# A change to a kernel

A Trainium2 kernel in raw Bass. Each change is traced through the code before it is run; then its result is given, and at the end why.

## The inputs

From the reference program:

~~~python
kernel_name = 'mk_vit_tower_d2_tok_img768_r4_566277'
~~~

The reference program's inputs, by name, type and shape:

~~~text
x: float32 [32, 3, 96, 96]
L0_tok_W: float32 [192, 768]
L0_tok_b: float32 [192]
L0_attn_W_q: float32 [192, 192]
L0_attn_W_k: float32 [192, 192]
L0_attn_W_v: float32 [192, 192]
L0_ffn_input_ids: int32 [1, 512]
L0_ffn_gate_w: float32 [192, 8]
L0_ffn_gate_bias: float32 [8]
L0_ffn_w1: float32 [8, 192, 768]
L0_ffn_w2: float32 [8, 768, 192]
L0_ffn_w3: float32 [8, 192, 768]
L0_ffn_w1s: float32 [192, 768]
L0_ffn_w2s: float32 [768, 192]
L0_ffn_w3s: float32 [192, 768]
L1_attn_Wq: float32 [192, 192]
L1_attn_Wk: float32 [192, 192]
L1_attn_Wv: float32 [192, 192]
L1_attn_Wu: float32 [192, 192]
L1_attn_Wg: float32 [36, 192]
L1_attn_Wo: float32 [192, 192]
L1_attn_prior_mu: float32 [1, 1, 12, 16]
L1_attn_prior_log_tau: float32 [1, 1, 12, 1]
L1_ffn_shared_gate: float32 [192, 384]
L1_ffn_shared_up: float32 [192, 384]
L1_ffn_shared_down: float32 [384, 192]
L1_ffn_routed_gate: float32 [3, 192, 384]
L1_ffn_routed_up: float32 [3, 192, 384]
L1_ffn_routed_down: float32 [3, 384, 192]
L1_ffn_router_w: float32 [192, 3]
L1_ffn_routing_bias: float32 [3]
~~~

## The kernel

This version passes the check below. Parts that the changes do not touch are left out, as marked.

~~~python
from contextlib import ExitStack
import concourse.bass as bass
from concourse import mybir
F32 = mybir.dt.float32
F32R = mybir.dt.float32r
I32 = mybir.dt.int32
ALU = mybir.AluOpType
ACT = mybir.ActivationFunctionType
AX = mybir.AxisListType
IMAGES, CHANNELS, SIDE, PATCH = 32, 3, 96, 16
SEQ = (SIDE // PATCH) ** 2
TOK = IMAGES * SEQ
D = 192
P = 128
TILES = TOK // P
CH = 3
CHW = TOK // CH
PATCH_K = CHANNELS * PATCH * PATCH // P
GI = 3
GW = GI * SEQ
# ... lines 21 to 24 left out
HEADS = 12
HD = D // HEADS
# ... lines 27 to 32 left out
PICKS = 2
WT = 256
WORKS = (PICKS * TOK - E0) // WT + E0
SLOTS = WORKS * WT
FULL = -(-TOK // WT)
# ... lines 38 to 41 left out
LN_TILES = (((0, 4), (4, 7), (7, 9)),) + (((0, 3), (3, 6), (6, 9)),) * 3
LN_BANKS = (((5, 6), (7, 0), (1, 4)), ((4, 5), (4, 5), (7, 4)), ((0, 1), (6, 7), (0, 1)), ((4, 5), (4, 5), (7, 6)))
XW1 = D + 1
ZROWS = SLOTS // P // 4
SPARE = P * ZROWS
RING = (5, 6, 2)
# ... lines 48 to 53 stand in the diff
C_TRI = C_MASK + GW
C_COS = C_TRI + GW
C_SIN = C_COS + HD
C_T = C_SIN + HD
C_RT = C_T + 1
C_NRT = C_RT + 1
C_LOW = C_NRT + 1
# ... lines 61 to 64 left out
NCONST = C_WORK + WORKS
R_TOKB = 0
R_GB = R_TOKB + D
R_RB = R_GB + E0
R_MU = R_RB + E1P
R_TAU = R_MU + D
NROWS = R_TAU + HEADS
# ... lines 72 to 81 left out
OUTPUT = [(k, n, OUT_BANKS[i], next((OUT_ORDER[j] for j in range(i - 1, -1, -1) if OUT_BANKS[j] == OUT_BANKS[i]),
# ... lines 83 to 87 left out
        self.width = width
        self.fc = width // P
        self.cols = 4 * width + self.fc * D
        self.pieces = 4 + 2
MOE0, MOE1 = Moe(E0, F0), Moe(E1, F1)
class Steps:
    def __init__(self, eng, sem):
        self.eng, self.sem, self.n = eng, sem, 0
    def step(self, ins):
        ins.then_inc(self.sem, 1)
        self.n += 1
    def settle(self):
        self.eng.wait_ge(self.sem, self.n)
    def link(self, ins):
        self.step(ins)
        self.settle()
def tower(nc, patches, tokw, consts, rows, wa, l1w, wo, moe0w, moe0d, moe1w, xs, ys, out):
    xs = nc.dram_tensor("marked_rows", (SLOTS, XW1), F32, kind="Internal").ap()
    ys = ys.rearrange("w s d -> (w s) d")
    with ExitStack() as ctx:
# ... lines 108 to 118 left out
        const = sb("const", [P, NCONST])
        row = sb("row", [P, NROWS])
# ... lines 121 to 141 left out
        tau = sb("tau", [GW, HEADS])
        tmu = sb("tmu", [GW, D])
        tden = sb("tden", [GW, HEADS])
# ... lines 145 to 162 left out
        W0 = []
        with r1a:
            for b in range(2):
                W0.append(dict(
                    stage=sb(f"stage{b}", [P, 4 * F0], F32, r1a),
# ... lines 168 to 195 left out
        with r1b:
# ... lines 197 to 199 left out
            qkw = sb("qkw", [GW, 2, 2, 2, HEADS, SLOT], F32, r1b)
# ... lines 201 to 209 left out
            for b in range(2):
                W1.append(dict(
                    stage=sb(f"stage1{b}", [P, MOE1.cols], F32, r1b),
# ... lines 213 to 223 left out
        ld_stage = [sem(f"ld_stage{b}") for b in range(2)]
# ... lines 225 to 235 left out
        rt_z, rt_neg, rt_e, rt_u, rt_ln, rt_sp, rt_sc = (
            sem("rt_" + s) for s in ("z", "neg", "e", "u", "ln", "sp", "sc"))
# ... lines 238 to 240 left out
        ld_w2 = [sem(f"ld_w2{b}") for b in range(2)]
        ld_x = [sem(f"ld_x{b}") for b in range(4)]
        marked, copied, numbered = sem("marked"), sem("copied"), sem("numbered")
        st_y = [sem(f"st_y{b}") for b in range(2)]
# ... lines 245 to 250 left out
        (l1_proj, l1_out, l1_chain, l1_read, l1_s, l1_ex, l1_eg, l1_tau, l1_zero) = (
            sem("l1_" + s) for s in ("proj", "out", "chain", "read", "s", "ex", "eg", "tau", "zero"))
# ... lines 253 to 270 left out
        PBLK = [(2 * j, min(2 * j + 2, TILES)) for j in range(5)]
        @block.sync
        def _(sp):
            sp.dma_start(tokw_sb[:], tokw).then_inc(ld_tokw, 16)
            for j, (t0, t1) in enumerate(PBLK):
                a, b = t0 * P * PATCH_K, t1 * P * PATCH_K
                sp.dma_start(patch[:, a:b], patches[:, a:b]).then_inc(ld_patch[j], 16)
                if j == 0:
                    sp.dma_start(row[:], rows).then_inc(ld_row, 16)
                    sp.dma_start(const[:], consts).then_inc(ld_const, 16)
            sp.dma_start(W0[0]["stage"][:, 0:2 * NWA], wa).then_inc(ld_stage[0], 16)
            sp.dma_start(W0[1]["stage"][:, 0:2 * QKVG], l1w).then_inc(ld_stage[1], 16)
            sp.dma_start(wo_sb[:], wo).then_inc(ld_wo, 16)
            S = moe_sems[0]
            sp.wait_ge(split_lo, 2)
            sp.dma_start(W0[0]["stage"][:], moe0w[0]).then_inc(ld_stage[0], 16)
            sp.dma_start(W0[0]["down"].rearrange("p a b -> p (a b)"), moe0d[0]).then_inc(ld_w2[0], 16)
            sp.wait_ge(zero_set, 2)
            xz = xs.rearrange("(p j) d -> p (j d)", p=P)
            for j in range(4):
                sp.dma_start(xz[:, j * ZROWS * XW1:(j + 1) * ZROWS * XW1],
                             zero[:].rearrange("p r d -> p (r d)")).then_inc(zeroed, 16)
            sp.wait_ge(split_lo, 4)
            sp.wait_ge(r_eid, 1)
            experts = {}
# ... lines 296 to 307 stand in the diff
                if n > 4:
                    sp.wait_ge(x_T, n - 4)
                    sp.wait_ge(st_y[n % 2], 16 * (n - 4 + n % 2))
                rows = xs[(n - 1) * WT:n * WT, :].rearrange("(a p) d -> p a d", p=P)
                sp.dma_start(XR[n % 4][:, :, 0:D], rows[:, :, 0:D]).then_inc(ld_x[n % 4], 16)
                sp.dma_start(XR[n % 4][:, :, D:256 + 1], rows[:, :, P:XW1]).then_inc(ld_x[n % 4], 16)
            load_weights(1)
            load_down(1)
            load_weights(2)
            sp.wait_ge(scattered, 16 * PICKS * TILES)
            load_rows(1)
            load_rows(2)
# ... lines 320 to 328 stand in the diff
                for j in range(PICKS):
                    a = SPARE + j * TOK + c * CHW
                    sp.dma_start(G[:, 3 * c:3 * c + 3, j, :], ys[a:a + CHW, :].rearrange(
                        "(t p) d -> p t d", p=P)).then_inc(ld_g[c], 16)
            sp.wait_ge(ln_var, 3 * CH)
            for n in range(MOE1.works):
                if n >= 2:
                    sp.wait_ge(moe_sems[1]["w_lo"], MOE1.pieces * (n - 1))
                sp.dma_start(W1[n % 2]["stage"][:], moe1w[n]).then_inc(ld_stage1[n % 2], 16)
            last = (MOE1.works - 1) * TILES
            for c in range(CH):
                sp.wait_ge(moe_sems[1]["acc_done"], last + 3 * (c + 1))
                sp.dma_start(out.rearrange("(t p) d -> p t d", p=P)[:, 3 * c:3 * c + 3, :],
                             H[:, 3 * c:3 * c + 3, :]).then_inc(stored, 16)
            sp.wait_ge(stored, 16 * CH)
        def moe_pe(pe, m, W, A, S, n, odd, first, between={}):
            FC = m.fc
            def gate_up(c):
                if first:
                    pe.wait_ge(ln_lo, 20 + 2 * c)
                if c == 0:
                    pe.wait_ge(S["w_lo"], n * m.pieces + m.pieces)
                for fc in range(FC):
                    par = ((3 * odd + c) * FC + fc) % 2
                    if not (first and c == 0 and fc < 2):
                        pe.wait_ge(S["h_ready"], n * (3 * FC) + (c * FC + fc - 1))
# ... lines 355 to 360 left out
                    last.then_inc(S["gu_ready"], 1)
            def down(nn, o, c):
                q = (o * 3 + c) % 2
                pe.wait_ge(S["hl_ready"], nn * (3 * FC) + (c + 1) * FC)
                for t in range(3):
                    d = 9 * nn + 3 * c + t
                    if d >= 4:
                        pe.wait_ge(S["acc_done"], d - 3)
# ... lines 369 to 381 left out
                    last.then_inc(S["down_ready"], 1)
# ... lines 383 to 416 left out
        def moe_weights_act(act, m, W, S, L, n, odd, i, used, n_pairs):
            if i == 0:
                act.wait_ge(L[odd], n_pairs)
                if used is not None:
                    act.wait_ge(S["down_ready"], used)
            src, hi = split_hi_piece(m, W, odd, i)
            nc.scalar.activation(hi, src, ACT.Copy).then_inc(S["w_hi"], 1)
        def moe_weights_pool(pool, m, W, S, n, odd, pieces=None):
            for i in range(m.pieces) if pieces is None else pieces:
                if i or n:
                    pool.wait_ge(S["w_lo"], n * m.pieces + i)
                pool.wait_ge(S["w_hi"], n * m.pieces + (i + 1))
                src, hi, dst = split_lo_piece(m, W, odd, i)
                nc.gpsimd.tensor_tensor(dst, src, hi.bitcast(F32), ALU.subtract).then_inc(S["w_lo"], 1)
        def moe_act(act, m, W, A, S, L, n, odd, first, last, n_pairs, between={}):
            FC = m.fc
            for c in range(CH):
                for fc in range(FC):
                    par = ((3 * odd + c) * FC + fc) % 2
                    k1 = c * FC + fc + 1
                    act.wait_ge(S["gu_ready"], n * (3 * FC) + k1)
                    if not (first and k1 <= 2):
                        act.wait_ge(S["h_ready"], n * (3 * FC) + (k1 - 2))
                    nc.scalar.activation(A["s"][par][:], bank[par][:, 0:CHW], ACT.Silu).then_inc(S["silu_ready"], 1)
# ... lines 441 to 445 left out
                    if not last and 0 <= i < m.pieces:
                        used = n * 9 if not first else None
                        moe_weights_act(act, m, W, S, L, n + 1, 1 - odd, i, used, n_pairs)
        def moe_high(act, m, A, S, n, odd, k):
# ... lines 450 to 452 left out
            act.wait_ge(S["h_ready"], n * (3 * FC) + (k + 1))
# ... lines 454 to 461 left out
        def moe_acc(dve, m, S, n, c, weight):
            for t in range(3):
                tile = 3 * c + t
                dve.wait_ge(S["down_ready"], n * 9 + (tile + 1))
                if weight is None:
                    nc.vector.tensor_tensor(H[:, tile, :], bank[4 + (9 * n + tile) % 4][:, 0:D], H[:, tile, :],
                                            ALU.add).then_inc(S["acc_done"], 1)
                else:
                    dve.wait_ge(S["acc_done"], n * 9 + (tile - 8))
                    nc.vector.scalar_tensor_tensor(
                        out=H[:, tile, :], in0=bank[4 + (9 * n + tile) % 4][:, 0:D], scalar=weight(tile),
                        in1=H[:, tile, :], op0=ALU.mult, op1=ALU.add).then_inc(S["acc_done"], 1)
        def moe_dve(dve, m, A, S, n, odd, first, weight, before, between={}):
            FC = m.fc
            for c in range(CH):
                for fc in range(FC):
                    par = ((3 * odd + c) * FC + fc) % 2
                    k1 = c * FC + fc + 1
                    dve.wait_ge(S["gu_ready"], n * (3 * FC) + k1)
                    dve.wait_ge(S["silu_ready"], n * (3 * FC) + k1)
                    if not (first and k1 <= 2):
                        dve.wait_ge(S["hl_ready"], n * (3 * FC) + (k1 - 2))
                    nc.vector.tensor_tensor(A["hf"][par][:], bank[2 + par][:, 0:CHW], A["s"][par][:],
                                            ALU.mult).then_inc(S["h_ready"], 1)
                    if not (first and k1 == 1):
                        moe_low(dve, m, A, S, n, odd, k1 - 2)
                    if k1 in between:
                        between[k1]()
                if c == 0 and not first:
                    moe_acc(dve, m, S, n - 1, 2, before)
                elif c > 0:
# ... lines 493 to 498 stand in the diff
                xc = slice(c * CHW, (c + 1) * CHW)
                xpart = [X01h[:, xc], X01h[:, xc], X01l[:, xc], X2h[:, xc], X2l[:, xc]]
            else:
                h, l = XWh[n], XWl[n]
                xpart = [h[:, 0:WT], h[:, 0:WT], l[:, 0:WT], h[:, WT:2 * WT], l[:, WT:2 * WT]]
            return list(zip(xpart, ws))
        def gate_bank(fc, routed):
# ... lines 506 to 539 stand in the diff
                    if isinstance(n, int) and n == 1:
# ... lines 541 to 549 stand in the diff
        def e_rows(pe, n, at, loaded):
            pe.wait_ge(ld_x[at], loaded)
            if isinstance(n, int) and n == 1:
                pe.wait_ge(S0["acc_done"], 3)
            else:
                pe.wait_ge(x_lo, n - 1)
            for half in range(2):
                for t in range(WT // P):
# ... lines 558 to 568 stand in the diff
                                 ACT.Copy).then_inc(S0["w_hi"], 1)
        def e_split_low(engine, eng, n, par):
            for i in range(4):
                eng.wait_ge(S0["w_hi"], n * 4 + (i + 1))
                if i or not isinstance(n, int) or n:
                    eng.wait_ge(S0["w_lo"], n * 4 + i)
                mat, two = i // 2, i % 2
                src = W0[par]["stage"][:, (2 * mat + two) * F0:(2 * mat + two + 1) * F0]
                if two:
                    dst = W0[par]["t"][64:P, mat, :]
                    ins = engine.tensor_tensor(dst, src[64:P], dst.bitcast(F32), ALU.subtract)
                else:
# ... lines 581 to 592 stand in the diff
                    e_split_act(act, *following[:2], fc, *following[2:])
                if fc in between:
                    between[fc]()
            if rows is not None:
                e_rows_high(act, *rows)
        def e_rows_high(act, n, par, used):
            act.wait_ge(x_T, n)
# ... lines 600 to 623 stand in the diff
                e_rows_low(dve, *rows)
            if before is not None:
                before()
        def e_rows_low(dve, n, par):
# ... lines 628 to 636 stand in the diff
            if sent is not None:
                dve.wait_ge(st_y[par], sent)
            for t in range(WT // P):
                dve.wait_ge(S0["down_ready"], n * 2 + (8 + t))
                nc.vector.tensor_copy(YO[par][:, t, :], bank[e_bank(t)][:, 0:D]).then_inc(y_done, 1)
        @block.tensor
        def _(pe):
            def transposes(k, c):
# ... lines 645 to 647 left out
                t0, t1 = LN_TILES[k][c]
# ... lines 649 to 653 left out
            def embed(j, tiles):
                t0, t1 = PBLK[j]
# ... lines 656 to 766 left out
            e_gate_up(pe, 0, 0, 0, 0, range(1, 2))
# ... lines 768 to 774 left out
            router(3 * D, E0, range(6, 9), rt_z)
            e_gate_up(pe, 0, 0, 0, 0, range(2, FC0))
            pe.wait_ge(r_sel, 1)
            nc.tensor.matmul(bank[7][:, 0:(TILES + 1) * E0], const[:, C_ONE:C_ONE + P], selsum[:], start=True,
# ... lines 779 to 801 stand in the diff
            e_pe(4, 0, (1, 64), 32)
            with pe.Fori(0, (WORKS - 8) // 4, 1) as i:
                e_pe(i * 4 + 5, 1, (2, i * 32 + 64), i * 32 + 48)
                e_pe(i * 4 + 6, 0, (3, i * 32 + 64), i * 32 + 48)
                e_pe(i * 4 + 7, 1, (0, i * 32 + 64), i * 32 + 64)
                e_pe(i * 4 + 8, 0, (1, i * 32 + 96), i * 32 + 64)
# ... lines 808 to 814 stand in the diff
            def chain(i):
                kind, j = CHAIN[i]
# ... lines 817 to 822 stand in the diff
                    for g in range(g0, g1):
                        last = nc.tensor.matmul(bank[b][0:GW, (g - g0) * D:(g - g0 + 1) * D], tri,
                                                QK[:, g, 2 * D:3 * D], start=True, stop=True)
                    last.then_inc(l1_chain, 1)
# ... lines 827 to 847 left out
            for g in range(GROUPS):
# ... lines 849 to 853 left out
                pe.wait_ge(ln_lo, 12 + 2 * -(-min((g + 1) * GW, TOK) // CHW) if g != 6 else 18)
# ... lines 855 to 899 left out
            def head_out(i):
                kind, n, b, used = OUTPUT[i]
                if i == 0:
                    pe.wait_ge(l1_read, len(CHAIN))
                if used is not None:
                    pe.wait_ge({"t": l1_oTc, "f": l1_h}[used[0]], used[1] + 1)
# ... lines 906 to 951 left out
            for n in range(MOE1.works):
                down = moe_pe(pe, MOE1, W1, A1, S1, n, n % 2, n == 0,
# ... lines 954 to 956 left out
        def _(act):
# ... lines 958 to 961 left out
            def high(k, c):
                act.wait_ge(ln_xt, 3 * k + c + 1)
                t0, t1 = LN_TILES[k][c]
                for x, b in zip((X01h, X2h), LN_BANKS[k][c]):
                    nc.scalar.activation(x[:, t0 * P:t1 * P], bank[b][:, 0:(t1 - t0) * P], ACT.Copy).then_inc(ln_hi, 1)
            def split_weights(s, wh, w2, n):
                act.wait_ge(ld_stage[s], 16)
                nc.scalar.activation(wh[:], W0[s]["stage"][:, 0:n], ACT.Copy).then_inc(split_hi, 1)
                nc.scalar.activation(w2[:], W0[s]["stage"][:, n:2 * n], ACT.Copy).then_inc(split_hi, 1)
# ... lines 971 to 983 left out
            def exponents(b):
                g0, g1 = BATCHES[b]
                act.wait_ge(a0_shift, b + 1)
                nc.scalar.activation(Pm[:, g0:g1, :], Pm[:, g0:g1, :], ACT.Exp,
                                     scale=float(D) ** -0.5).then_inc(a0_exp, 1)
# ... lines 989 to 1013 left out
            for i in range(4):
                projected_qk(1, i)
            turned_out(0)
# ... lines 1017 to 1022 stand in the diff
                e_split_act(act, 0, 0, i, 32, None)
            for i in range(2):
                projected_v(1, i)
            exponents(2)
# ... lines 1027 to 1030 left out
            e_split_act(act, 0, 0, 3, 32, None)
# ... lines 1032 to 1038 left out
            def softplus():
                high(1, 2)
                for c in range(CH):
                    t0, t1 = LN_TILES[1][c]
                    act.wait_ge(ln_y, 3 + c + 1)
                    nc.scalar.activation(Y2[:, t0:t1, 0:D], Y[:, t0:t1, 0:D], ACT.Copy).then_inc(copied, 1)
                act.wait_ge(rt_neg, 1)
                nc.scalar.activation(rt[1][:], rt[1][:], ACT.Exp).then_inc(rt_e, 1)
                act.wait_ge(rt_u, 1)
                nc.scalar.activation(rt[3][:], rt[2][:], ACT.Ln).then_inc(rt_ln, 1)
# ... lines 1049 to 1072 stand in the diff
                    nc.scalar.activation(QK[:, g, half * L1H:(half + 1) * L1H],
                                         bank[(2 * g + half) % 6][0:GW, 0:L1H], ACT.Copy).then_inc(l1_out, 1)
            def exps(b):
                g0, g1 = BATCHES[b]
                act.wait_ge(l1_out, 2 * g1)
                nc.scalar.activation(EG[:, g0:g1, :], QK[:, g0:g1, 4 * D:QKVG], ACT.Exp, scale=-1.0).then_inc(l1_eg, 1)
                act.wait_ge(l1_read, CHAIN.index(("st", b)) + 1)
                cols = slice(g0 * GW, g1 * GW)
                nc.scalar.activation(sT[:, cols], sT[:, cols], ACT.Exp).then_inc(l1_ex, 1)
# ... lines 1082 to 1193 left out
        def _(pool):
# ... lines 1195 to 1201 left out
            for s, (st, wh, wl, w2, n) in enumerate(((0, WAh, WAl, WA2, NWA), (1, L1h, L1l, L12, QKVG))):
                stage = W0[st]["stage"]
                pool.wait_ge(split_hi, 2 * s + 1)
                pool.wait_ge(*((split_lo, 2 * s) if s else (pads, 4)))
                nc.gpsimd.tensor_tensor(wl[:], stage[:, 0:n], wh[:].bitcast(F32), ALU.subtract).then_inc(split_lo, 1)
# ... lines 1207 to 1214 left out
            pool.wait_ge(S0["w_lo"], 4)
# ... lines 1216 to 1221 left out
            for t in range(TILES):
                for j, rows in enumerate((Y, Y2)):
                    nc.gpsimd.indirect_dma_start(
                        out=xs, out_offset=bass.IndirectOffsetOnAxis(ap=idx[:, j, t:t + 1], axis=0),
                        in_=rows[:, t, 0:XW1], in_offset=None).then_inc(scattered, 16)
            pool.wait_ge(scattered, 16 * PICKS * TILES)
            e_split_low(nc.gpsimd, pool, 2, 0)
            def send_home(n):
                pool.wait_ge(x_T, n)
                for t in range(WT // P):
                    pool.wait_ge(y_done, n * 2 + (t - 1))
                    nc.gpsimd.indirect_dma_start(
                        out=ys, out_offset=bass.IndirectOffsetOnAxis(ap=XR[n % 4][:, t, 256:257].bitcast(I32), axis=0),
                        in_=YO[n % 2][:, t, :], in_offset=None).then_inc(st_y[n % 2], 16)
            for n in range(3, WORKS + 1):
                if n > 4:
                    pool.wait_ge(st_y[n % 2], 16 * (n - 4 + n % 2))
                e_split_low(nc.gpsimd, pool, n, n % 2)
# ... lines 1240 to 1247 stand in the diff
            pool.wait_ge(l1_zero, 1)
            def rotate(j):
                g0, g1 = PAIRS[j]
                n, hh = g1 - g0, HD // 2
                pool.wait_ge(l1_out, 2 * g1)
                src = QK[:, g0:g1, 0:2 * D].rearrange("p g (h d) -> p g h d", d=HD)
                B4 = rotB[j % 2][:, 0:n, :].rearrange("p g (h d) -> p g h d", d=HD)
                for i in range(2):
                    a, b = i * hh, (1 - i) * hh
                    table = const[0:GW, C_SIN + a:C_SIN + a + hh].unsqueeze(1).unsqueeze(1)
                    nc.gpsimd.tensor_tensor(B4[:, :, :, a:a + hh], src[:, :, :, b:b + hh],
                                            table.to_broadcast([GW, n, 2 * HEADS, hh]), ALU.mult).then_inc(l1_rb, 1)
# ... lines 1260 to 1276 left out
            def head_norm(b, ready, factor, op, done):
                g0, g1 = BATCHES[b]
                pool.wait_ge(ready, b + 1)
# ... lines 1280 to 1292 left out
            for g in range(GROUPS):
# ... lines 1294 to 1307 left out
                pool.wait_ge(S1["w_lo"], i + 1)
# ... lines 1309 to 1313 left out
        def _(dve):
            own = Steps(dve, dve_step)
            def statistics(k, c):
                t0, t1 = LN_TILES[k][c]
# ... lines 1318 to 1323 left out
                nc.vector.tensor_scalar(ve[:, t0:t1], mv[:, t0:t1, 1], EPS, None, ALU.add).then_inc(ln_var, 1)
            def normal(k, c):
                t0, t1 = LN_TILES[k][c]
# ... lines 1327 to 1332 left out
                nc.vector.tensor_copy(Y[:, t0:t1, D:256], Y[:, t0:t1, P:D]).then_inc(ln_y, 1)
            def low(k, c):
                t0, t1 = LN_TILES[k][c]
                for i, (xl, xh) in enumerate(((X01l, X01h), (X2l, X2h))):
                    dve.wait_ge(ln_hi, 6 * k + 2 * c + i + 1)
                    nc.vector.tensor_tensor(xl[:, t0 * P:t1 * P], bank[LN_BANKS[k][c][i]][:, 0:(t1 - t0) * P],
                                            xh[:, t0 * P:t1 * P].bitcast(F32), ALU.subtract).then_inc(ln_lo, 1)
# ... lines 1340 to 1352 left out
            def share(sc, E, comb_out, clip):
# ... lines 1354 to 1359 left out
                own.link(nc.vector.reciprocal(rsum[1][:], rsum[0][:]))
                own.link(nc.vector.tensor_tensor(comb_out, rnk.rearrange("p (t e) -> p t e", e=E),
                                                 rsum[1][:].unsqueeze(2).to_broadcast([P, TILES, E]), ALU.mult))
            def pair(b, t0, t1):
                return bank[b][:, 0:(t1 - t0) * D].rearrange("p (t d) -> p t d", d=D)
            dve.wait_ge(ld_const, 16)
            counts = const[:, C_WORK:C_WORK + WORKS]
            own.link(nc.vector.tensor_reduce(lane[:, 0:1], const[:, C_BEFORE:C_BEFORE + P], AX.X, ALU.add))
            own.link(nc.vector.tensor_scalar(lane[:, 1:2], lane[:, 0:1], -1.0, float(P - 1), ALU.mult, ALU.add))
            nc.vector.tensor_scalar(token[:], counts[:, 0:TILES], float(P), lane[:, 1:2], ALU.mult,
                                    ALU.add).then_inc(numbered, 1)
            own.link(nc.vector.tensor_scalar(lane[:, 0:1], lane[:, 1:2], float(ZROWS), None, ALU.mult))
# ... lines 1372 to 1377 stand in the diff
                own.step(nc.vector.tensor_tensor(H[:, t0:t1, :], pair(j, t0, t1), bias.to_broadcast([P, t1 - t0, D]),
                                                 ALU.add))
            def shift(b):
                g0, g1 = BATCHES[b]
# ... lines 1382 to 1384 left out
                own.link(nc.vector.tensor_tensor(
                    pm, bank[S_BANK[b]][0:GW, 0:n * GW].rearrange("p (g q) -> p g q", q=GW),
                    amask.unsqueeze(1).to_broadcast([GW, n, GW]), ALU.add))
# ... lines 1388 to 1390 left out
            def divide(b):
# ... lines 1392 to 1397 left out
                nc.vector.tensor_tensor(pm, pm, rr[:, g0:g1].unsqueeze(2).to_broadcast([GW, n, GW]),
                                        ALU.mult).then_inc(a0_p, 1)
            def attended(b):
                for i in range(2 * b, 2 * b + 2):
                    t0, t1, at = BACK[i]
# ... lines 1403 to 1464 left out
            def choose():
# ... lines 1466 to 1468 left out
                for t in range(TILES):
                    ins = nc.vector.tensor_tensor(selsum[:, (t + 1) * E0:(t + 2) * E0], selsum[:, t * E0:(t + 1) * E0],
# ... lines 1471 to 1501 left out
            def experts():
# ... lines 1503 to 1508 left out
                nc.vector.tensor_scalar(eid[:], eidf[:], 1.0, float(E0), ALU.add, ALU.min).then_inc(r_eid, 1)
# ... lines 1510 to 1516 left out
            for fc in range(2):
                e_clip(dve, 0, fc, CHW)
                e_product(dve, 0, 0, fc, CHW)
# ... lines 1520 to 1523 left out
            e_product(dve, 0, 0, 2, CHW)
            e_clip(dve, 0, 4, CHW)
            bases()
            slots()
            e_product(dve, 0, 0, 3, CHW)
            e_clip(dve, 0, 5, CHW)
# ... lines 1530 to 1565 stand in the diff
                    for t in range(3 * c, 3 * c + 3):
                        own.step(nc.vector.scalar_tensor_tensor(
                            out=H[:, t, :], in0=G[:, t, j, :], scalar=wpick[:, j, t:t + 1], in1=H[:, t, :],
                            op0=ALU.mult, op1=ALU.add))
                    own.settle()
# ... lines 1571 to 1576 stand in the diff
            normal(2, 1)
            mixture(2)
            low(2, 1)
            statistics(2, 2)
            normal(2, 2)
            low(2, 2)
            def gw(ap):
                return ap.rearrange("p g (h d) -> p g h d", d=HD)
            def chain(i):
# ... lines 1586 to 1590 left out
                if kind == "us":
# ... lines 1592 to 1598 left out
                    nc.vector.tensor_tensor(ES[:, g0:g1, HEADS:2 * HEADS], UB[:, g0:g1],
                                            tden[:].unsqueeze(1).to_broadcast([GW, n, HEADS]),
                                            ALU.mult).then_inc(l1_s, 1)
                elif kind == "st":
# ... lines 1603 to 1605 left out
                    nc.vector.tensor_tensor(
                        sT[:, g0 * GW:g1 * GW].rearrange("p (i s) -> p i s", s=SEQ), src,
                        m.unsqueeze(2).to_broadcast([HEADS, n * GI, SEQ]), ALU.subtract).then_inc(l1_read, 1)
# ... lines 1609 to 1611 left out
                else:
# ... lines 1613 to 1624 left out
                    nc.vector.tensor_tensor(ga, cum[:, :, HEADS:2 * HEADS], be, ALU.mult).then_inc(l1_read, 1)
# ... lines 1626 to 1628 left out
            def cosines(j):
# ... lines 1630 to 1633 left out
                nc.vector.tensor_tensor(gw(rotA[j % 2][:, 0:n, :]), gw(QK[:, g0:g1, 0:2 * D]),
                                        table.to_broadcast([GW, n, 2 * HEADS, HD]), ALU.mult).then_inc(l1_ra, 1)
# ... lines 1636 to 1640 left out
            def widen_queries(j):
# ... lines 1642 to 1652 left out
                nc.vector.tensor_tensor(CK[o][:, 1, 0:n, :], ES[:, g0:g1, HEADS:2 * HEADS],
                                        rn[o][:, 0:n, HEADS:2 * HEADS], ALU.mult).then_inc(l1_ck, 1)
# ... lines 1655 to 1662 left out
                for i in range(3):
                    ins = nc.vector.tensor_tensor(
# ... lines 1665 to 1670 left out
            def masks(g):
                if g >= 2:
                    dve.wait_ge(l1_O, g - 1)
                for k in range(3):
                    dve.wait_ge(l1_A, 3 * g + k + 1)
                    nc.vector.tensor_tensor(
                        AT[g % 2][:, 4 * k:4 * k + 4, :], bank[3 + k][0:GW, 0:4 * GW].rearrange(
                            "p (h q) -> p h q", q=GW),
                        tri.unsqueeze(1).to_broadcast([GW, 4, GW]), ALU.mult).then_inc(l1_Am, 1)
            def head_means(b):
# ... lines 1681 to 1683 left out
                nc.vector.tensor_scalar(HM[:, g0:g1], HM[:, g0:g1], 1.0 / HD, None, ALU.mult).then_inc(l1_mu, 1)
# ... lines 1685 to 1690 left out
            def head_factors(b):
                g0, g1 = BATCHES[b]
                dve.wait_ge(l1_std, b + 1)
                nc.vector.reciprocal(HR[:, g0:g1], HV[:, g0:g1]).then_inc(l1_hr, 1)
# ... lines 1695 to 1748 left out
            def router1():
# ... lines 1750 to 1752 left out
                nc.vector.tensor_tensor(
                    z3.rearrange("p (t e) -> p t e", e=E1),
                    bank[7][:, 0:TILES * E1P].rearrange("p (t e) -> p t e", e=E1P)[:, :, 0:E1],
                    row[:, R_RB:R_RB + E1].unsqueeze(1).to_broadcast([P, TILES, E1]), ALU.add).then_inc(rt1_b, 1)
# ... lines 1757 to 1772 left out
def kernel(**inputs):
# ... lines 1774 to 1779 left out
    side = SIDE // PATCH
# ... lines 1781 to 1805 left out
    rows = np.broadcast_to(vec[None, :], (P, NROWS))
# ... lines 1807 to 1825 left out
    xs = nc.dram_tensor("slots_in", (SLOTS, D), F32, kind="Internal").ap()
# ... lines 1827 to 1830 left out
~~~

## The check

Each version is built for the chip and then run in the instruction-level simulator with its race detector on. The run must end, and the outputs must be finite and agree with the reference within bounds. A version can fail by a data race, a semaphore race, a deadlock, NaN or inf, wrong values, a read of memory that it has not written, or a refusal by the build. The simulator fills memory that was never written with NaN and refuses most reads of bytes that still belong to an earlier tile.

## Change 1, to the kernel above

~~~diff
--- before.py
+++ after.py
@@ -48,6 +48,10 @@
 S_BANK, PT_BANK, PV_BANK = (3, 7, 0), (1, 1, 0), ((3, 4), (7, 1), (2, 6))
 SHARED_AT = ((4, 0), (4, 1), (5, 0), (5, 1), (6, 0), (6, 1), (4, 0), (4, 1), (5, 0))
 SHARED_ADD = ((0, 2, 4), (2, 4, 5), (4, 6, 6), (6, 8, 4), (8, 9, 5))
+TAIL = WORKS + 1
+TAIL_AT = ((6, 0), (6, 1), (7, 0))
+TAIL_ADD = ((6, 8, 6), (8, 9, 7))
+AHEAD = 2
 BACK = ((0, 2, 3), (2, 3, 4), (3, 5, 7), (5, 6, 1), (6, 8, 6), (8, 9, 3))
 C_ID = 0
 C_MASK = C_ID + P
@@ -296,12 +300,18 @@
             def load_weights(n):
                 if n >= 2:
                     sp.wait_ge(S["w_lo"], 4 * (n - 1))
+                if n == TAIL:
+                    sp.dma_start(W0[n % 2]["stage"][:], moe0w[0]).then_inc(ld_stage[n % 2], 16)
+                    return
                 experts[n] = sp.value_load(eid[0:1, n - 1:n], min_val=1, max_val=E0)
                 sp.dma_start(W0[n % 2]["stage"][:], moe0w[bass.ds(experts[n], 1)].rearrange(
                     "e p c -> (e p) c")).then_inc(ld_stage[n % 2], 16)
             def load_down(n):
                 if n >= 2:
                     sp.wait_ge(S["down_ready"], 9 + 2 * (n - 2))
+                if n == TAIL:
+                    sp.dma_start(W0[n % 2]["down"].rearrange("p a b -> p (a b)"), moe0d[0]).then_inc(ld_w2[n % 2], 16)
+                    return
                 sp.dma_start(W0[n % 2]["down"].rearrange("p a b -> p (a b)"), moe0d[bass.ds(
                     experts[n], 1)].rearrange("e p c -> (e p) c")).then_inc(ld_w2[n % 2], 16)
             def load_rows(n):
@@ -320,9 +330,9 @@
             for n in range(2, WORKS + 1):
                 if n > 2:
                     load_rows(n)
-                if n < WORKS:
-                    load_weights(n + 1)
+                load_weights(n + 1)
                 load_down(n)
+            load_down(TAIL)
             for par in range(2):
                 sp.wait_ge(st_y[par], 16 * WORKS)
             for c in range(CH):
@@ -493,6 +503,10 @@
                     moe_acc(dve, m, S, n, c - 1, weight)
         FC0 = MOE0.fc
         S0, S1 = moe_sems
+        def units(n):
+            return (n + 1) * FC0 + AHEAD
+        TAIL_U = units(TAIL) - AHEAD
+        TAIL_D = 9 + 2 * WORKS
         def e_operands(n, c, w, cols):
             ws = [w["h"][cols], w["l"][cols], w["h"][cols], w["t"][cols], w["t"][cols]]
             if c is not None:
@@ -506,34 +520,34 @@
             return (0, 1, 7)[fc % 3] if routed else fc % 2
         def e_silu(fc, width, routed):
             return bank[gate_bank(fc, True)][:, 0:width] if routed else A0["s"][fc % 2][:, 0:width]
-        def e_gate_up(pe, q, n, par, c, units=range(MOE0.fc)):
+        def e_gate_up(pe, u, n, par, c, these=range(MOE0.fc)):
             width = WT if c is None else CHW
-            if units[0] == 0:
+            if these[0] == 0 or n == TAIL:
                 if c is None:
                     pe.wait_ge(x_lo, n)
                 pe.wait_ge(S0["w_lo"], n * 4 + 4)
-            for fc in units:
+            for fc in these:
                 if c is not None or (isinstance(n, int) and n == 1 and fc < 2):
-                    if not (isinstance(q, int) and q == 0 and fc < 2):
-                        pe.wait_ge(S0["silu_ready"], q * FC0 + (fc - 1))
+                    if not (isinstance(u, int) and u == 0 and fc < 2):
+                        pe.wait_ge(S0["silu_ready"], u + (fc - 1))
                 elif not (isinstance(n, int) and n == 1 and fc == 2):
-                    pe.wait_ge(S0["h_ready"], q * FC0 + (fc - 2))
-                if not (isinstance(q, int) and q == 0 and fc < 2):
-                    pe.wait_ge(S0["clip_ready"], q * FC0 + (fc - 1))
+                    pe.wait_ge(S0["h_ready"], u + (fc - 2))
+                if not (isinstance(u, int) and u == 0 and fc < 2):
+                    pe.wait_ge(S0["clip_ready"], u + (fc - 1))
                 for mat in range(2):
                     for i, (x, w) in enumerate(e_operands(par, c, W0[par], (slice(0, P), mat,
                                                                             slice(fc * P, fc * P + P)))):
                         b = 2 + fc % 2 if mat else gate_bank(fc, c is None)
                         last = nc.tensor.matmul(bank[b][:, 0:width], w, x, start=(i == 0), stop=(i == 4))
                 last.then_inc(S0["gu_ready"], 1)
-        def e_down(pe, q, qpar, n, par, shared, loaded):
-            pe.wait_ge(S0["h_ready"], q * FC0 + FC0)
+        def e_down(pe, u, qpar, n, par, shared, loaded, these=range(MOE0.fc)):
+            pe.wait_ge(S0["h_ready"], u + these[-1] + 1)
             pe.wait_ge(ld_w2[par], loaded)
             for t in range(3 if shared else 2):
                 if shared:
-                    at, side = SHARED_AT[3 * q + t]
+                    at, side = TAIL_AT[t] if n == TAIL else SHARED_AT[u // FC0 * 3 + t]
                     dst = bank[at][:, side * D:(side + 1) * D]
-                    if q == 2 and side == 0:
+                    if u == 2 * FC0 and side == 0:
                         pe.wait_ge(S0["acc_done"], at - 3)
                 else:
                     dst = bank[e_bank(t)][:, 0:D]
@@ -541,9 +555,9 @@
                         pe.wait_ge(S0["acc_done"], len(SHARED_ADD))
                     else:
                         pe.wait_ge(y_done, n * 2 + (t - 3))
-                for fc in range(FC0):
+                for fc in these:
                     last = nc.tensor.matmul(dst, A0["h"][qpar][:, fc, t * P:(t + 1) * P], W0[par]["down"][:, fc, :],
-                                            start=(fc == 0), stop=(fc == FC0 - 1))
+                                            start=(fc == these[0]), stop=(fc == these[-1]))
                 last.then_inc(S0["down_ready"], 1)
         def e_bank(t):
             return 4 + (1 + t) % 2
@@ -558,11 +572,11 @@
                     last = nc.tensor.transpose(bank[6][:, half * WT + t * P:half * WT + (t + 1) * P],
                                                XR[at][:, t, half * P:(half + 1) * P], ident)
             last.then_inc(x_T, 1)
-        def e_split_act(act, n, par, i, staged, q):
+        def e_split_act(act, n, par, i, staged, used):
             if i == 0:
                 act.wait_ge(ld_stage[par], staged)
-                if q is not None:
-                    act.wait_ge(S0["gu_ready"], q * FC0)
+                if used is not None:
+                    act.wait_ge(S0["gu_ready"], used)
             mat, two = i // 2, i % 2
             nc.scalar.activation(W0[par]["t" if two else "h"][:, mat, :],
                                  W0[par]["stage"][:, (2 * mat + two) * F0:(2 * mat + two + 1) * F0],
@@ -581,12 +595,12 @@
                     ins = engine.tensor_tensor(W0[par]["l"][:, mat, :], src, W0[par]["h"][:, mat, :].bitcast(F32),
                                                ALU.subtract)
                 ins.then_inc(S0["w_lo"], 1)
-        def e_act(act, q, width, following, rows, between={}):
+        def e_act(act, u, width, following, rows, between={}, these=range(MOE0.fc)):
             routed = width == WT
-            for fc in range(FC0):
-                act.wait_ge(S0["gu_ready"], q * FC0 + (fc + 1))
-                if not routed and not (isinstance(q, int) and q == 0 and fc < 2):
-                    act.wait_ge(S0["h_ready"], q * FC0 + (fc - 1))
+            for fc in these:
+                act.wait_ge(S0["gu_ready"], u + (fc + 1))
+                if not routed and not (isinstance(u, int) and u == 0 and fc < 2):
+                    act.wait_ge(S0["h_ready"], u + (fc - 1))
                 nc.scalar.activation(e_silu(fc, width, routed), bank[gate_bank(fc, routed)][:, 0:width],
                                      ACT.Silu).then_inc(S0["silu_ready"], 1)
                 if following is not None and fc < 4:
@@ -600,24 +614,24 @@
             if used is not None:
                 act.wait_ge(S0["gu_ready"], used)
             nc.scalar.activation(XWh[par][:], bank[6][:], ACT.Copy).then_inc(x_hi, 1)
-        def e_clip(dve, q, fc, width):
-            dve.wait_ge(S0["gu_ready"], q * FC0 + (fc + 1))
-            if width == CHW and not (q == 0 and fc < 2):
-                dve.wait_ge(S0["h_ready"], q * FC0 + (fc - 1))
+        def e_clip(dve, u, fc, width):
+            dve.wait_ge(S0["gu_ready"], u + (fc + 1))
+            if width == CHW and not (u == 0 and fc < 2):
+                dve.wait_ge(S0["h_ready"], u + (fc - 1))
             nc.vector.tensor_scalar(A0["t"][fc % 2][:, 0:width], bank[2 + fc % 2][:, 0:width], LIMIT, -LIMIT,
                                     ALU.min, ALU.max).then_inc(S0["clip_ready"], 1)
-        def e_product(dve, q, qpar, fc, width):
-            dve.wait_ge(S0["silu_ready"], q * FC0 + (fc + 1))
-            dve.wait_ge(S0["clip_ready"], q * FC0 + (fc + 1))
+        def e_product(dve, u, qpar, fc, width):
+            dve.wait_ge(S0["silu_ready"], u + (fc + 1))
+            dve.wait_ge(S0["clip_ready"], u + (fc + 1))
             nc.vector.scalar_tensor_tensor(out=A0["h"][qpar][:, fc, 0:width], in0=e_silu(fc, width, width == WT),
                                            scalar=SILU_LIMIT, in1=A0["t"][fc % 2][:, 0:width], op0=ALU.min,
                                            op1=ALU.mult).then_inc(S0["h_ready"], 1)
-        def e_dve(dve, q, qpar, width, freed, rows, before, between={}):
+        def e_dve(dve, u, qpar, width, freed, rows, before, between={}, these=range(MOE0.fc)):
             if freed is not None:
                 dve.wait_ge(S0["down_ready"], freed)
-            for fc in range(FC0):
-                e_clip(dve, q, fc, width)
-                e_product(dve, q, qpar, fc, width)
+            for fc in these:
+                e_clip(dve, u, fc, width)
+                e_product(dve, u, qpar, fc, width)
                 if fc in between:
                     between[fc]()
             if rows is not None:
@@ -628,9 +642,8 @@
             dve.wait_ge(x_hi, n)
             nc.vector.tensor_tensor(XWl[par][:], bank[6][:], XWh[par][:].bitcast(F32),
                                     ALU.subtract).then_inc(x_lo, 1)
-        def e_acc(dve, i):
-            t0, t1, at = SHARED_ADD[i]
-            dve.wait_ge(S0["down_ready"], t1)
+        def e_acc(dve, t0, t1, at, ready):
+            dve.wait_ge(S0["down_ready"], ready)
             nc.vector.tensor_tensor(H[:, t0:t1, :], bank[at][:, 0:(t1 - t0) * D].rearrange("p (t d) -> p t d", d=D),
                                     H[:, t0:t1, :], ALU.add).then_inc(S0["acc_done"], 1)
         def e_copy(dve, n, par, sent):
@@ -779,23 +792,23 @@
                              stop=False)
             nc.tensor.matmul(bank[7][:, 0:TILES * E0], const[:, C_BEFORE:C_BEFORE + P], sel[:], start=False,
                              stop=True).then_inc(r_pos, 1)
-            e_gate_up(pe, 1, 0, 0, 1)
+            e_gate_up(pe, FC0, 0, 0, 1)
             e_down(pe, 0, 0, 0, 0, True, 16)
-            e_down(pe, 1, 1, 0, 0, True, 16)
-            e_gate_up(pe, 2, 0, 0, 2)
+            e_down(pe, FC0, 1, 0, 0, True, 16)
+            e_gate_up(pe, 2 * FC0, 0, 0, 2, range(AHEAD))
             e_rows(pe, 1, 1, 32)
-            e_down(pe, 2, 0, 0, 0, True, 16)
+            e_down(pe, 2 * FC0, 0, 0, 0, True, 16, range(AHEAD))
             def e_pe(n, par, rows, w2_loaded):
                 if isinstance(n, int) and n == 1:
-                    e_gate_up(pe, n + 2, n, par, None, range(3))
+                    e_gate_up(pe, units(n), n, par, None, range(3))
                     e_rows(pe, n + 1, *rows)
-                    e_gate_up(pe, n + 2, n, par, None, range(3, FC0))
+                    e_gate_up(pe, units(n), n, par, None, range(3, FC0))
                 else:
-                    e_gate_up(pe, n + 2, n, par, None)
+                    e_gate_up(pe, units(n), n, par, None)
                     if rows is not None:
                         e_rows(pe, n + 1, *rows)
                 if w2_loaded is not None:
-                    e_down(pe, n + 1, 1 - par, n - 1, 1 - par, False, w2_loaded)
+                    e_down(pe, units(n - 1), 1 - par, n - 1, 1 - par, False, w2_loaded)
             e_pe(1, 1, (2, 32), None)
             e_pe(2, 0, (3, 32), 16)
             e_pe(3, 1, (0, 32), 32)
@@ -808,7 +821,9 @@
             for n in range(WORKS - 3, WORKS):
                 e_pe(n, n % 2, ((n + 1) % 4, 32 * ((n + 4) // 4)), 8 * n + 8 * (n % 2))
             e_pe(WORKS, 0, None, 8 * WORKS)
-            e_down(pe, WORKS + 2, 0, WORKS, 0, False, 8 * WORKS + 16)
+            e_down(pe, units(WORKS), 0, WORKS, 0, False, 8 * WORKS + 16)
+            e_gate_up(pe, TAIL_U, TAIL, 1, 2, range(AHEAD, FC0))
+            e_down(pe, TAIL_U, 1, TAIL, 1, True, 8 * WORKS + 16, range(AHEAD, FC0))
             transposes(2, 0)
             pe.wait_ge(split_lo, 4)
             l13 = (L1h, L1l, L12)
@@ -817,6 +832,8 @@
                 b = CHAIN_BANK[i]
                 if i >= 2:
                     pe.wait_ge(l1_read, i - 1 if i < CHAIN_AT[-1] else i)
+                else:
+                    pe.wait_ge(S0["acc_done"], len(SHARED_ADD) + len(TAIL_ADD))
                 if kind == "us":
                     g0, g1 = PAIRS[j]
                     pe.wait_ge(l1_out, 2 * g1)
@@ -1017,6 +1034,8 @@
             e_split_act(act, 0, 0, 0, 32, None)
             mixed_out(0)
             exponents(1)
+            act.wait_ge(l1_tau, 1)
+            nc.scalar.activation(tau[:], tau[:], ACT.Exp).then_inc(l1_tau, 1)
             for i in range(4):
                 projected_qk(2, i)
             for i in range(1, 3):
@@ -1049,24 +1068,26 @@
                 act.wait_ge(rt_sp, 1)
                 nc.scalar.activation(rt[4][:], rt[3][:], ACT.Sqrt).then_inc(rt_sc, 1)
             e_act(act, 0, CHW, None, None, {1: softplus})
-            e_act(act, 1, CHW, None, None)
+            e_act(act, FC0, CHW, None, None)
             for i in range(4):
                 e_split_act(act, 1, 1, i, 32, None)
-            e_act(act, 2, CHW, None, None)
+            e_act(act, 2 * FC0, CHW, None, None, these=range(AHEAD))
             for i in range(4):
-                e_split_act(act, 2, 0, i, 48, 3)
+                e_split_act(act, 2, 0, i, 48, 2 * FC0 + AHEAD)
             e_rows_high(act, 1, 1, None)
-            e_act(act, 3, WT, None, None, {3: lambda: e_rows_high(act, 2, 0, None)})
-            e_act(act, 4, WT, (3, 1, 48, 4), (3, 1, 24))
-            e_act(act, 5, WT, (4, 0, 64, 5), (4, 0, 30))
-            e_act(act, 6, WT, (5, 1, 64, 6), (5, 1, 36))
+            e_act(act, units(1), WT, None, None, {3: lambda: e_rows_high(act, 2, 0, None)})
+            e_act(act, units(2), WT, (3, 1, 48, units(2)), (3, 1, units(2)))
+            e_act(act, units(3), WT, (4, 0, 64, units(3)), (4, 0, units(3)))
+            e_act(act, units(4), WT, (5, 1, 64, units(4)), (5, 1, units(4)))
             with act.Fori(0, (WORKS - 6) // 2, 1) as i:
-                e_act(act, i * 2 + 7, WT, (i * 2 + 6, 0, i * 16 + 80, i * 2 + 7), (i * 2 + 6, 0, i * 12 + 42))
-                e_act(act, i * 2 + 8, WT, (i * 2 + 7, 1, i * 16 + 80, i * 2 + 8), (i * 2 + 7, 1, i * 12 + 48))
-            e_act(act, WORKS + 1, WT, (WORKS, 0, 8 * WORKS + 32, WORKS + 1), (WORKS, 0, FC0 * (WORKS + 1)))
-            e_act(act, WORKS + 2, WT, None, None)
-            act.wait_ge(l1_tau, 1)
-            nc.scalar.activation(tau[:], tau[:], ACT.Exp).then_inc(l1_tau, 1)
+                e_act(act, i * 12 + units(5), WT, (i * 2 + 6, 0, i * 16 + 80, i * 12 + units(5)),
+                      (i * 2 + 6, 0, i * 12 + units(5)))
+                e_act(act, i * 12 + units(6), WT, (i * 2 + 7, 1, i * 16 + 80, i * 12 + units(6)),
+                      (i * 2 + 7, 1, i * 12 + units(6)))
+            e_act(act, units(WORKS - 1), WT, (WORKS, 0, 8 * WORKS + 32, units(WORKS - 1)),
+                  (WORKS, 0, units(WORKS - 1)))
+            e_act(act, units(WORKS), WT, (TAIL, 1, 8 * WORKS + 32, units(WORKS)), None)
+            e_act(act, TAIL_U, CHW, None, None, these=range(AHEAD, FC0))
             def project(g):
                 act.wait_ge(l1_proj, g + 1)
                 for half in range(2):
@@ -1240,8 +1261,13 @@
                 pool.wait_ge(S0["w_lo"], 4 * n + 4)
                 if n > 3:
                     send_home(n - 3)
-            for n in range(WORKS - 2, WORKS + 1):
-                send_home(n)
+            pool.wait_ge(S0["w_lo"], 4 * WORKS + 4)
+            send_home(WORKS - 2)
+            pool.wait_ge(st_y[0], 16 * (WORKS - 2))
+            e_split_low(nc.gpsimd, pool, TAIL, 1)
+            pool.wait_ge(S0["w_lo"], 4 * TAIL + 4)
+            send_home(WORKS - 1)
+            send_home(WORKS)
             for par in range(2):
                 pool.wait_ge(st_y[par], 16 * WORKS)
             nc.gpsimd.memset(qkw[:].rearrange("p a b c h d -> p (a b c h) d")[:, :, 3 * HD:SLOT], 0.0).then_inc(l1_zero, 1)
@@ -1372,6 +1398,16 @@
             nc.vector.tensor_scalar(spare[:], counts[:, 0:ZROWS], lane[:, 0:1], None, ALU.add).then_inc(numbered, 1)
             dve.wait_ge(ld_row, 16)
             bias = row[:, R_TOKB:R_TOKB + D].unsqueeze(1)
+            nc.vector.tensor_scalar(tau[:], row[0:GW, R_TAU:R_TAU + HEADS], -50.0, 30.0, ALU.max,
+                                    ALU.min).then_inc(l1_tau, 1)
+            def prior():
+                dve.wait_ge(l1_tau, 2)
+                own.step(nc.vector.tensor_tensor(tmu[:].rearrange("p (h d) -> p h d", d=HD),
+                                                 row[0:GW, R_MU:R_MU + D].rearrange("p (h d) -> p h d", d=HD),
+                                                 tau[:].unsqueeze(2).to_broadcast([GW, HEADS, HD]), ALU.mult))
+                own.link(nc.vector.tensor_scalar(tden[:], tau[:], const[0:GW, C_T:C_T + 1], None, ALU.add))
+                own.link(nc.vector.reciprocal(tau[:], tden[:]))
+                own.link(nc.vector.tensor_scalar(tden[:], tau[:], -1.0 / float(HD) ** 0.5, None, ALU.mult))
             def embedded(j):
                 t0, t1 = PBLK[j]
                 dve.wait_ge(tok_done, j + 1)
@@ -1530,36 +1566,29 @@
             e_product(dve, 0, 0, 4, CHW)
             experts()
             e_product(dve, 0, 0, 5, CHW)
-            e_dve(dve, 1, 1, CHW, None, None, None)
+            e_dve(dve, FC0, 1, CHW, None, None, None)
             e_split_low(nc.vector, dve, 1, 1)
-            for i in range(3):
-                e_acc(dve, i)
-            e_dve(dve, 2, 0, CHW, 3, None, None)
-            e_rows_low(dve, 1, 1)
-            for i in range(3, 5):
-                e_acc(dve, i)
-            e_dve(dve, 3, 1, WT, 6, None, None, {3: lambda: e_rows_low(dve, 2, 0)})
-            e_dve(dve, 4, 0, WT, 9, (3, 1), lambda: e_copy(dve, 1, 1, None))
-            e_dve(dve, 5, 1, WT, 11, (4, 0), lambda: e_copy(dve, 2, 0, None))
-            e_dve(dve, 6, 0, WT, 13, (5, 1), lambda: e_copy(dve, 3, 1, 32))
-            with dve.Fori(0, (WORKS - 6) // 2, 1) as i:
-                e_dve(dve, i * 2 + 7, 1, WT, i * 4 + 15, (i * 2 + 6, 0), lambda: e_copy(dve, i * 2 + 4, 0, i * 32 + 32))
-                e_dve(dve, i * 2 + 8, 0, WT, i * 4 + 17, (i * 2 + 7, 1), lambda: e_copy(dve, i * 2 + 5, 1, i * 32 + 64))
-            e_dve(dve, WORKS + 1, 1, WT, 2 * WORKS + 3, (WORKS, 0), lambda: e_copy(dve, WORKS - 2, 0, 16 * WORKS - 64))
-            e_dve(dve, WORKS + 2, 0, WT, 2 * WORKS + 5, None, lambda: e_copy(dve, WORKS - 1, 1, 16 * WORKS - 32))
-            e_copy(dve, WORKS, 0, 16 * WORKS - 32)
-            t_col, inv_t, neg_inv_t = (const[0:GW, c:c + 1] for c in (C_T, C_RT, C_NRT))
-            nc.vector.tensor_scalar(tau[:], row[0:GW, R_TAU:R_TAU + HEADS], -50.0, 30.0, ALU.max,
-                                    ALU.min).then_inc(l1_tau, 1)
-            dve.wait_ge(l1_tau, 2)
-            own.step(nc.vector.tensor_tensor(tmu[:].rearrange("p (h d) -> p h d", d=HD),
-                                             row[0:GW, R_MU:R_MU + D].rearrange("p (h d) -> p h d", d=HD),
-                                             tau[:].unsqueeze(2).to_broadcast([GW, HEADS, HD]), ALU.mult))
-            own.link(nc.vector.tensor_scalar(tden[:], tau[:], t_col, None, ALU.add))
-            own.link(nc.vector.reciprocal(tau[:], tden[:]))
-            own.link(nc.vector.tensor_scalar(tden[:], tau[:], -1.0 / float(HD) ** 0.5, None, ALU.mult))
+            prior()
             share(sc, E0, comb[:], True)
             weights()
+            for t0, t1, at in SHARED_ADD[0:3]:
+                e_acc(dve, t0, t1, at, t1)
+            e_dve(dve, 2 * FC0, 0, CHW, 3, None, None, these=range(AHEAD))
+            e_rows_low(dve, 1, 1)
+            for t0, t1, at in SHARED_ADD[3:5]:
+                e_acc(dve, t0, t1, at, t1)
+            e_dve(dve, units(1), 1, WT, 6, None, None, {3: lambda: e_rows_low(dve, 2, 0)})
+            e_dve(dve, units(2), 0, WT, 9, (3, 1), lambda: e_copy(dve, 1, 1, None))
+            e_dve(dve, units(3), 1, WT, 11, (4, 0), lambda: e_copy(dve, 2, 0, None))
+            e_dve(dve, units(4), 0, WT, 13, (5, 1), lambda: e_copy(dve, 3, 1, 32))
+            with dve.Fori(0, (WORKS - 6) // 2, 1) as i:
+                e_dve(dve, i * 12 + units(5), 1, WT, i * 4 + 15, (i * 2 + 6, 0), lambda: e_copy(dve, i * 2 + 4, 0, i * 32 + 32))
+                e_dve(dve, i * 12 + units(6), 0, WT, i * 4 + 17, (i * 2 + 7, 1), lambda: e_copy(dve, i * 2 + 5, 1, i * 32 + 64))
+            e_dve(dve, units(WORKS - 1), 1, WT, 2 * WORKS + 3, (WORKS, 0), lambda: e_copy(dve, WORKS - 2, 0, 16 * WORKS - 64))
+            e_dve(dve, units(WORKS), 0, WT, 2 * WORKS + 5, None, lambda: e_copy(dve, WORKS - 1, 1, 16 * WORKS - 32))
+            e_copy(dve, WORKS, 0, 16 * WORKS - 32)
+            e_dve(dve, TAIL_U, 1, CHW, 2 * WORKS + 7, None, None, these=range(AHEAD, FC0))
+            t_col, inv_t, neg_inv_t = (const[0:GW, c:c + 1] for c in (C_T, C_RT, C_NRT))
             def mixture(c):
                 dve.wait_ge(ld_g[c], 16 * PICKS)
                 for j in range(PICKS):
@@ -1571,6 +1600,9 @@
             mixture(0)
             statistics(2, 0)
             normal(2, 0)
+            for t0, t1, at in TAIL_ADD:
+                e_acc(dve, t0, t1, at, TAIL_D + t1 - 6)
+            dve.wait_ge(S0["acc_done"], len(SHARED_ADD) + len(TAIL_ADD))
             mixture(1)
             low(2, 0)
             statistics(2, 1)
~~~

### Trace

1. The diff, in order.
   - Constants: `TAIL = WORKS + 1`, `TAIL_AT`, `TAIL_ADD`, `AHEAD = 2`.
   - SP: a TAIL reload of `moe0w[0]` and `moe0d[0]` into `W0[1]`, on `ld_stage[1]` and `ld_w2[1]`.
   - Helpers: `q*FC0` becomes a unit count `u`, with a subset `these`.
   - `e_down` gains `TAIL_AT`; `e_acc` takes explicit arguments.
   - PE: shared chunk 2 runs units 0-1 early and 2-5 after the routed works. `chain` gains an `acc_done` wait.
   - ACT: the tau Exp moves early, and the split and silu of the tail are added.
   - Pool: the tail low split comes before two `send_home` calls.
   - DVE: tau, `prior`, `share` and `weights` move early. The tail products and two adds are new.

2. Constants. The old `i * 12 + 42` for `i * 2 + 7` gives FC0 = 6. The left-out E0 sets WORKS; 16 fits the loops (E0 = 8), and the formulas are checked at 16. Shared units number 6 + 6 + 2 = 14, and `units(1)` = 14. `units(16)` = 104, ending at 110. `TAIL_U` = 108, and its first fc is 2, so unit 110. All three engines count the same. Old row and split limits shift by -4: `e_rows_high` for row 3 waits `gu_ready` 20, which is the end of work 1. Row 16 waits 98, the end of work 14. The middle loop trip i = 2 gives work 9 at 62 = `units(9)`. These agree.

3. Symbolic values. Does `n == TAIL` compare a loop register? `these[0] == 0 or n == TAIL` short-circuits for full ranges, and every loop call has one. In `e_down` the comparisons stand under `shared`, which is False in loops. No new comparison reaches a register.

4. SP counts. `ld_stage[1]`: l1w 16, eight odd works 128, tail 16, total 160 = `8 * WORKS + 32`. The load waits `w_lo` 64, after work 15's split. `ld_w2[1]`: 128 + 16 = 144 = `8 * WORKS + 16`; the load waits `down_ready` 39, and 9 + 2*15 = 39, so `down[1]` is free. Each load is issued only after the previous value was consumed, so no wait can be met by mixed increments.

5. Split of the tail. ACT `i == 0` waits `gu_ready` 104, so gate_up(15) is done with `W0[1]`. `w_hi` runs 69..72, and Pool waits 69..72. `w_lo` reaches 72 = `n * 4 + 4`, which PE awaits. Stage, h, l and t are all fully written.

6. Does Pool deadlock? It sends work 14, waits `st_y[0]` 224 (seven works at 32), then splits the tail before sending 15 and 16. The split needs ACT in `e_act(units(16))`, which needs PE gate_up(16), which needs `w_lo` 68 and `x_lo` 16; both precede. DVE's `e_copy(15)` needs `st_y[1]` 224 (works to 13), and `e_copy(16)` needs `st_y[0]` 224. Both were sent earlier, so no cycle forms.

7. PSUM at the tail. The routed silu stays in banks 0, 1 and 7 until the product. Tail fc = 2 writes bank 0 after waiting `silu_ready` 109. Is the product still reading it? PE already passed `h_ready >= 110` in `e_down(pe, units(WORKS), ...)`, so banks 0, 1, 7, 2 and 3 are free. For fc = 4, silu 111 covers bank 0 and clip 111 covers bank 2. Down output goes to bank 6 (last read by `e_rows_low(16)`, covered by `x_lo` 16) and bank 7 (covered by `h_ready` 110). The two halves of bank 6 are successive closed groups, and per the Trainium skill's PSUM page a later `first_mm` clears bits, not data.

8. SBUF of the tail. `A0["h"][1]` is freed by `down_ready` 39, exactly work 15. `A0["s"]` and `A0["t"]` wait `h_ready` u+fc-1. Down reads only fc 2..5, the units just written. The early part sums fc 0, 1 with start and stop at those ends. Both parts add to H, so the sum is complete.

9. The adds. Early `SHARED_AT[u // FC0 * 3 + t]` gives rows 0, 3, 6. Tail adds wait 41 + 2 and 41 + 3. `acc_done` 7 is awaited before `mixture(1)`, and `mixture(2)` follows. `mixture(0)` touches tiles 0-2 only. The earlier H[6:8] add is complete transitively, since PE waited `acc_done` 5.

10. After the tail, transposes(2, 0) write banks 0 and 1; tail `h_ready` 114 covers them. Banks 6 and 7 for transposes(2, 1) depend on lines left out, but the data they need, `normal(2, 1)`, comes after the `acc_done` 7 wait on DVE. `chain` waits 7 for its first two entries; the adds need only PE's earlier work. X01 and X2 are rewritten by ACT only after `ln_xt` 7, which PE signals after the tail matmuls.

11. Moved tau. DVE writes it after `ld_row`, ACT takes `l1_tau` 1 and gives 2, and DVE waits 2. The first step of `prior` is settled by its next link before tau is overwritten. `tau`, `tmu` and `tden` are declared without a region. The early `share` needs `rt_sc`, produced in `softplus` inside the first `e_act`, before products that DVE has already passed.

12. Region reuse. `qkw` is in `r1b`, W0 in `r1a`. Pool's `memset(qkw...)` waits only `st_y` 256 on both. Formerly this implied every W0 and A0 read had ended; now PE's tail, which reads `W0[1]` and A0, can still be running. Does `qkw` share bytes with those? The earlier allocations of `r1b` and the order in `r1a` are left out. `qkw` follows at most a few tiles, and W0[0], which is finished by then, comes first in `r1a`. The overlap cannot be established from printed lines. G, filled by SP after the same waits, raises the same question, with its declaration left out. `W1` stage loads wait `ln_var` 9, which DVE reaches after the tail adds.

13. Weighing. Counts, banks, weights and sums close. The riskiest new access is PE's tail reading `W0[1]` and A0 beside the Pool memset of `qkw`; a data race is possible only if the hidden layout overlaps. For the PSUM side, the closing line is `pe.wait_ge(S0["h_ready"], u + these[-1] + 1)`. No printed fault is certain, so the forecast is a pass, with a race over the reused region as the main alternative.

Verdict before the run: it passes the check (chance of passing: 62 in 100).

### Result

The version failed with a data race.

~~~text
RaceCondition: Single-core race (core 0)
WRITE(qkw) without proper synchronization with prior op READ(w0h1) which is PE instruction #1726, but this WRITE is only synchronized with PE instructions through #1723.
Prior Instruction I-2379 :  PE Matmult out=[dt.float32@bank0_set:[[512, 128], [1, 384]]] in=[dt.float32r@X_set+1956:[[4752, 128], [1, 384]], dt.float32r@w0h1_set+256:[[1536, 128], [1, 128]]] start_tensor_calc=False stop_tensor_calc=False tile_size=(128, 128) tile_position=(0, 0) 
Current Instruction I-5354 :  PL Memset wait:S[st_y1]>=256 out=[dt.float32@qkw_set+48:[[6144, 108], [64, 96], [1, 16]]] mode=Const constant=0  update:S[l1_zero]++1
~~~

## Trying a fix

Step 12 raised this fault: the Pool memset of `qkw`, released by `st_y1` at 256, can overwrite `w0h1` with nothing ordering it after the read by PE's tail matmul #1726. Pool must wait for `down_ready` 44; SP's load of `G` stands behind the same `st_y` waits, and may have the same risk.

~~~diff
--- before.py
+++ after.py
@@ -336,4 +336,5 @@
             for par in range(2):
                 sp.wait_ge(st_y[par], 16 * WORKS)
+            sp.wait_ge(S["down_ready"], 9 + 2 * WORKS + 3)
             for c in range(CH):
                 for j in range(PICKS):
@@ -1271,4 +1272,5 @@
             for par in range(2):
                 pool.wait_ge(st_y[par], 16 * WORKS)
+            pool.wait_ge(S0["down_ready"], TAIL_D + 3)
             nc.gpsimd.memset(qkw[:].rearrange("p a b c h d -> p (a b c h) d")[:, :, 3 * HD:SLOT], 0.0).then_inc(l1_zero, 1)
             pool.wait_ge(l1_zero, 1)
~~~

Count 44 is 9 + 32 + 3, the tail's last down matmul, which follows every tail read of W0[1] and A0. Both waits stand after the tail's loads, low split and last sends, and PE needs neither `G` nor the memset to reach 44, so no cycle forms. The waits on `ln_var` for W1 already follow the tail. The main risk is a later fault in left-out lines that the first race hid. Chance of passing: 82 in 100.

The patched version passed the check.

The run confirms that with the waits in place no race is found; the patched version was not run on a chip. The Pool wait cures the reported fault. The SP wait rests on a guess about left-out lines: where `G` shares no bytes with `W0` or `A0` it is more order than needed. It gives up the overlap of the `G` loads with the tail.

## Why change 1 failed

The rule is that a write into reused bytes must be ordered after every earlier read and write of them by other engines, here by a wait for the last such read or for something ordered after it. The Trainium skill's TensorE page says that matmuls start and end in program order, so the increment on the last tail down matmul covers every tail read before it.

Before the change no expert-0 matmul followed the downs of work 16, so the waits on `st_y` covered them all.

A chip can be harmed: engines run independently, and zeros could land in weights still to be read.

The trace in hindsight. Step 12 reached the exact place and then let the question go because the layout was not established; step 13 turned that into a pass.

The remark that `qkw` follows "at most a few tiles" fits the three lines left out before it in `r1b`, but it says nothing of their sizes, so it could not rule the overlap out.

The printed code gave a clue. The two waits `pool.wait_ge(st_y[par], 16 * WORKS)` stand directly before a memset whose target has no link to `ys`. Their evident purpose is to hold `qkw` until the routed phase has left its memory. The change lengthened that phase for `W0[1]` and left the waits as they were.

How far `st_y` reaches could be counted. The final `send_home` needs `e_copy`, which waits for `down_ready` 40 and 41. Step 9 has the 41 as the base of the tail adds' waits, and the tail's downs end at 44.

Step 12's second question is the `G` load behind the same `st_y` waits. The patched version orders that load too, and the declaration of `G` is left out, so the printed lines do not show whether it met the tail's memory.

To carry over. When work is moved behind the point that used to end a memory region's use, find each first write into a region that may reuse it and check that its wait covers the moved reads and writes. A wait before a write that has no data link to it is a sign of such reuse.
